# A change to a kernel

A Trainium2 kernel in raw Bass. Each change is traced through the code before it is run; then its result is given, and at the end why.

## The inputs

From the reference program:

~~~python
kernel_name = 'mk_adj_preln_d2_adj_512_3db684'
~~~

The reference program's inputs, by name, type and shape:

~~~text
x: float32 [4096, 512]
adj: float32 [4096, 4096]
L0_gnn_W: float32 [8, 512, 64]
L0_gnn_a_origin: float32 [8, 64]
L0_gnn_a_dst: float32 [8, 64]
L1_gnn_Wks: float32 [8, 512, 64]
L1_gnn_Wqs: float32 [8, 512, 64]
L1_gnn_Wvs: float32 [8, 512, 64]
L1_gnn_Wo: float32 [8, 64, 512]
~~~

## The kernel

This version passes the check below. Parts that the changes do not touch are left out, as marked.

~~~python
import concourse.bass as bass
from concourse import mybir
from contextlib import ExitStack
F32 = mybir.dt.float32
BF16 = mybir.dt.bfloat16
# ... lines 6 to 11 stand in the diff
RMAX = bass.bass_isa.ReduceOp.max
P = 128
N = 4096
D = 512
H = 8
HD = D // H
NT = N // P
FC = D // P
PAIRS = H // 2
BLK = 512
NB = N // BLK
TB = BLK // P
CH = 4
KC = NT // CH
CW = N // CH
# ... lines 27 to 30 left out
E_TOP = 16384.0
HEADROOM1 = 60.0
# ... lines 33 to 38 stand in the diff
OWN = (5, 9, 11, 15, 17, 19, 25, 29, 31)
SHARED = [k for k in range(N // P) if k not in OWN]
BLOCKED = -2.0 ** 120
KB = 1024
def graph_layers(nc, x, adj, w0, a_dst, wk, wq, wv, wo, out):
    ctx = ExitStack()
    with ctx:
        def sb(name, shape, dt):
            return ctx.enter_context(nc.sbuf_tensor(name, shape, dt))
        def sem(name):
            return ctx.enter_context(nc.semaphore(name))
        adjt_dram = nc.dram_tensor("adjt_dram", [NT, P, N], U8, kind="Internal").ap()
        x1_dram = nc.dram_tensor("x1_dram", [N, D], F32, kind="Internal").ap()
        w_dram = nc.dram_tensor("w_dram", [4, P, 2 * FC * D], FP16, kind="Internal").ap()
        q_dram = nc.dram_tensor("q_dram", [NB, PAIRS, P, 2 * BLK], FP16, kind="Internal").ap()
        nodes = sb("nodes", [P, NT, D], F32)
        wide = sb("wide", [P, 96 * KB // 4], F32)
        work = sb("work", [P, 45568 // 4], F32)
        def part(region, at, nbytes, dt):
            return region[:, at // 4:(at + nbytes) // 4].bitcast(dt)
# ... lines 59 to 62 left out
        prod = part(wide, 22 * KB, 4 * KB, F32).rearrange("p (b n) -> p b n", b=2)
        wf = part(wide, 28 * KB, 32 * KB, F32).rearrange("p (m n) -> p m n", m=4)
        wsplit = part(wide, 60 * KB, 32 * KB, FP16).rearrange("p (m s n) -> p m s n", m=4, s=2)
        emx = part(wide, 0, 96 * KB, BF16).rearrange("p (t s n) -> p t s n", t=NT, s=3)
        emx_pair = part(wide, 0, 96 * KB, FP16).rearrange("p (t s n) -> p t s n", t=NT, s=3)
        tall = part(work, 38 * KB, KB, F32).rearrange("p (t h) -> p t h", t=NT)
        expt = part(work, 39 * KB, KB, F32).rearrange("p (t h) -> p t h", t=NT)
        esplit = part(work, 40 * KB, 3 * KB // 2, BF16).rearrange("p (t s h) -> p t s h", t=NT, s=3)
# ... lines 71 to 81 stand in the diff
        wo_sb = part(work, 24 * KB, 8 * KB, FP16).rearrange("p (s c n) -> p s c n", s=2, c=FC)
        hd = part(work, 32 * KB, 4 * KB, F32).rearrange("p (b n) -> p b n", b=2)
        keys = part(wide, 0, 64 * KB, FP16).rearrange("p (s r n) -> p s r n", s=2, r=PAIRS)
        htd = part(wide, 64 * KB, 16 * KB, FP16).rearrange("p (b s c n) -> p b s c n", b=2, s=2, c=FC)
# ... lines 86 to 96 stand in the diff
        ot = part(work, 32 * KB, 8 * KB, F32).rearrange("p (r n) -> p r n", r=PAIRS)
        ot_pair = part(work, 32 * KB, 8 * KB, FP16).rearrange("p (r s n) -> p r s n", r=PAIRS, s=2)
        identf = sb("identf", [P, P], F32)
        identb = sb("identb", [P, P], BF16)
        headones = sb("headones", [P, P], BF16)
        onesf = sb("onesf", [P, P], F32)
# ... lines 103 to 109 stand in the diff
        mva = sb("mva", [P, TB, 2], F32)
        std = sb("std", [P, NT], F32)
        rstd = sb("rstd", [P, NT], F32)
        nmr = sb("nmr", [P, NT], F32)
        small = sb("small", [P, 60], F32)
        ext = sb("ext", [P, 2 * H + 1], F32)
        ext_all = sb("ext_all", [P, 2 * H + 1], F32)
# ... lines 117 to 125 left out
        bank = [ctx.enter_context(nc.psum_tensor(f"bank{i}", [P, BLK], F32)) for i in range(6, 8)]
        score = [ctx.enter_context(nc.psum_tensor(f"score{i}", [P, 2, BLK], F32)) for i in range(SB)]
        bank = [sc[:, e, :] for sc in score for e in range(2)] + [b[:, :] for b in bank]
        AHEAD = 2
        consts_ready, waits_passed = sem("consts_ready"), sem("waits_passed")
        zeroed = sem("zeroed")
        x_in = [sem(f"x_in{g}") for g in range(2 * AHEAD + 1)]
        w0_in, adst_in = sem("w0_in"), sem("adst_in")
        stats_done, aggr_done = sem("stats_done"), sem("aggr_done")
        std_done, rstd_done, nmr_done = sem("std_done"), sem("rstd_done"), sem("nmr_done")
        a_h, a_tr, a_ht, a_mm, a_mx = sem("a_h"), sem("a_tr"), sem("a_ht"), sem("a_mm"), sem("a_mx")
        mva_done = sem("mva_done")
        a_prod, a_t = sem("a_prod"), sem("a_t")
        a_mabs, b_seq, b_flag = sem("a_mabs"), sem("b_seq"), sem("b_flag")
        ext_done, ext_all_done = sem("ext_done"), sem("ext_all_done")
        tsub_done, exp_done = sem("tsub_done"), sem("exp_done")
        e_zero = sem("e_zero")
# ... lines 143 to 153 stand in the diff
        w_in, w_out = sem("w_in"), sem("w_out")
        w_abs, w_max, w_inv, w_scale, w_scaled, w_hi, w_lo = (sem(n) for n in ("w_abs", "w_max", "w_inv", "w_scale", "w_scaled", "w_hi", "w_lo"))
        d_ht_hi, d_alpha = sem("d_ht_hi"), sem("d_alpha")
        d_h, d_tr, d_ht, d_v, d_vout = (sem(n) for n in ("d_h", "d_tr", "d_ht", "d_v", "d_vout"))
        d_qk, d_hi, d_lo, d_sq, d_nrm, d_nmax = (sem(n) for n in ("d_qk", "d_hi", "d_lo", "d_sq", "d_nrm", "d_nmax"))
        q_out = [sem(f"q_out{r}") for r in range(PAIRS)]
        d_nm2, d_nm2_all, d_sprod, d_root, d_shift = (sem(n) for n in ("d_nm2", "d_nm2_all", "d_sprod", "d_root", "d_shift"))
        q_in = [sem(f"q_in{r}") for r in range(PAIRS)]
        mask_in = [sem(f"mask_in{c}") for c in range(CH)]
        s_ready, s_exp, p_masked, pv_done, den_done = (sem(n) for n in ("s_ready", "s_exp", "p_masked", "pv_done", "den_done"))
        divided, ot_high = sem("divided"), sem("ot_high")
        pool_added, sums_joined = sem("pool_added"), sem("sums_joined")
        o_copied, rden_done, ot_done, wo_done, out_ready = (sem(n) for n in ("o_copied", "rden_done", "ot_done", "wo_done", "out_ready"))
        xo_in = [sem(f"xo_in{b}") for b in range(2)]
        out_stored = [sem(f"out_stored{b}") for b in range(2)]
# ... lines 169 to 183 left out
        after = {20: 0, 22: 1, 26: 2, 28: 3}
# ... lines 185 to 191 left out
        assert all(at % TOGETHER == 1 for at, (kind, k) in enumerate(ring) if kind == "scores" and k % NT in OWN)
        def projected(g, idx, s):
# ... lines 194 to 199 stand in the diff
        @block.sync
        def _(sp):
# ... lines 202 to 209 stand in the diff
                                     w0[:, c * P:(c + 1) * P, :].rearrange("h p d -> p h d")).then_inc(w0_in, 16)
                    sp.dma_start(adst, a_dst.rearrange("(o h) d -> o (h d)", o=1).broadcast_to([P, D])).then_inc(adst_in, 16)
            for m, w in enumerate((wq, wk, wv, wo)):
                for c in range(FC):
                    if m == 3:
                        sp.dma_start(wf[:, m, c * D:(c + 1) * D], wo[2 * c:2 * c + 2, :, :].rearrange("h d n -> (h d) n")).then_inc(w_in, 16)
                        continue
                    sp.dma_start(wf[:, m, c * D:(c + 1) * D].rearrange("p (h d) -> p h d", h=H),
# ... lines 218 to 247 stand in the diff
                sp.wait_ge(w_lo, m + 1)
                sp.dma_start(w_dram[m, :, :], wsplit[:, m, :, :].rearrange("p s n -> p (s n)")).then_inc(w_out, 16)
            store_split(0)
            store_split(1)
            for c in range(CH):
# ... lines 253 to 294 stand in the diff
                settled(sp)
                sp.dma_start(q_dram[bass.ds(g, 1), r, :, :].rearrange("o p n -> (o p) n"),
                             qst[:, r, :, :].rearrange("p s n -> p (s n)")).then_inc(q_out[r], 16)
            def load_q(qb, r):
                sp.wait_ge(s_ready, STEPS * qb + NT * (r + 1))
                settled(sp)
                sp.dma_start(qs[r].rearrange("p s n -> p (s n)"),
                             q_dram[bass.ds(qb, 1), r, :, :].rearrange("o p n -> (o p) n")).then_inc(q_in[r], 16)
# ... lines 303 to 309 stand in the diff
                for r in range(PAIRS):
                    store_q(g, r)
# ... lines 312 to 323 left out
            def load_block(qb):
# ... lines 325 to 330 left out
                load_mask(qb, CH - 1)
            def load_x1(qb, r):
                sp.wait_ge(out_stored[r % 2], 16 * (2 * qb + r // 2 + 1))
                settled(sp)
                sp.dma_start(xo[:, r % 2, :], x1_dram[bass.ds(qb * BLK + r * P, P), :]).then_inc(xo_in[r % 2], 16)
# ... lines 336 to 342 stand in the diff
                store_out(qb, 0)
                load_x1(qb, 2)
# ... lines 345 to 348 left out
            for b in range(2):
                sp.sem_inc(out_stored[b], 16)
# ... lines 351 to 354 left out
            for b in range(2):
                sp.wait_ge(out_stored[b], 16 * (2 * NB + 1))
        @block.gpsimd
        def _(pool):
# ... lines 359 to 387 left out
            for qb in range(NB):
                for r in range(PAIRS):
                    pair = PAIRS * qb + r
                    for n in range(1, len(SHARED)):
                        k = r * NT + SHARED[n]
                        pool.wait_ge(p_masked, STEPS * (qb + 1) + k + 1)
                        if n == 1:
                            pool.wait_ge(sums_joined, pair + 1)
                            nc.gpsimd.tensor_tensor(pool_sum, prob[:, (shared_place(k) - 1) % PB, :, :],
                                                    prob[:, shared_place(k) % PB, :, :], ALU.add).then_inc(pool_added, 1)
                        else:
                            pool.wait_ge(pool_added, POOL_ADDS * (pair + 1) + n - 1)
                            nc.gpsimd.tensor_tensor(pool_sum, pool_sum, prob[:, shared_place(k) % PB, :, :], ALU.add).then_inc(pool_added, 1)
        @block.scalar
# ... lines 402 to 408 stand in the diff
                nc.scalar.activation(std[:, bass.ds(g * TB, TB)], mv[:, bass.ds(g * TB, TB), 1], ACT.Sqrt, bias=eps_c).then_inc(std_done, 1)
            def norm_a(g, j):
# ... lines 411 to 414 left out
                nc.scalar.activation(ha[:, j, :], nodes[:, bass.ds(t, 1), :].rearrange("p o d -> p (o d)"), ACT.Relu,
                                     bias=nmr[:, bass.ds(t, 1)], scale=rstd[:, bass.ds(t, 1)]).then_inc(a_h, 1)
            def block_a(g, more_stats, more, weights=()):
                if more_stats:
                    std_a(g + AHEAD)
                for j in range(TB):
# ... lines 421 to 423 left out
                    if weights:
                        m = weights[j // 2]
                        if j % 2 == 0:
                            act.wait_ge(w_scale, 1)
                            nc.scalar.activation(wf[:, m, :], wf[:, m, :], ACT.Copy, scale=wscale[:, m:m + 1]).then_inc(w_scaled, 1)
                        else:
                            act.wait_ge(w_scaled, m + 1)
                            nc.scalar.copy(wsplit[:, m, 0, :], wf[:, m, :]).then_inc(w_hi, 1)
# ... lines 432 to 454 stand in the diff
                    for j in range(TB):
                        norm_a(0, j)
            with act.Fori(0, AHEAD + 2) as g:
                block_a(g, True, True)
            block_a(AHEAD + 2, True, True, (0, 1))
# ... lines 460 to 466 stand in the diff
            act.wait_ge(w_out, 16 * 4)
            act.wait_ge(b_flag, 1)
            is_wide = act.value_load(wide_range[0:1, 0:1], min_val=0, max_val=1)
            with act.If(is_wide > 0):
                nc.scalar.activation(esplit[:, :, 0, :], expt, ACT.Copy, scale=E_TOP).then_inc(e_hi, 1)
                act.wait_ge(e_rest, 1)
                nc.scalar.copy(esplit[:, :, 1, :], erest).then_inc(e_mid, 1)
                for g in range(NB + 1):
                    if g < NB:
                        act.wait_ge(b_val, g + 1)
                        nc.scalar.copy(emx[:, g * TB:(g + 1) * TB, 0, :], nodes[:, g * TB:(g + 1) * TB, :]).then_inc(b_hi, 1)
                    if g >= 1:
                        act.wait_ge(b_rest, g)
                        nc.scalar.copy(emx[:, (g - 1) * TB:g * TB, 1, :], nodes[:, (g - 1) * TB:g * TB, :]).then_inc(b_mid, 1)
            with act.Else():
                nc.scalar.activation(esplit_pair[:, :, 0, :], expt, ACT.Copy, scale=E_TOP).then_inc(e_hi, 1)
# ... lines 483 to 491 stand in the diff
            def norm_tile(t, j):
                act.wait_ge(d_tr, t + 1)
                nc.scalar.activation(hd[:, j % 2, :], nodes[:, bass.ds(t, 1), :].rearrange("p o d -> p (o d)"), ACT.Relu,
# ... lines 495 to 500 stand in the diff
                for j in range(TB):
                    t = g * TB + j
                    if not last:
                        norm_tile(t + TB, j)
                    act.wait_ge(d_v, 2 + t + 1)
                    settled(act)
                    nc.scalar.activation(nodes[:, bass.ds(t, 1), :].rearrange("p o d -> p (o d)"), bank[2 + j % 2], ACT.Copy,
                                         scale=vscale[:, bass.ds(t, 1)]).then_inc(d_vout, 1)
# ... lines 509 to 521 left out
            act.sem_inc(o_copied, 1)
            def copy_attention(qb, r, first=False):
                if r == 0 and not first:
                    act.wait_ge(wo_done, TB * qb)
                act.wait_ge(pv_done, PB + STEPS * qb + (r + 1) * NT)
                nc.scalar.copy(ot[:, r, :], bank[6]).then_inc(o_copied, 1)
            def attention_high(qb, r):
                act.wait_ge(divided, PAIRS * qb + r + 1)
# ... lines 530 to 536 stand in the diff
                        continue
                    if k + LEAD in OWN:
                        flip(qb, k + LEAD)
                    act.wait_ge(s_ready, STEPS * (qb + 1) + k + 1)
                    sc = score[at % SB][:, :, :]
                    if k % NT in OWN:
# ... lines 543 to 546 left out
                        nc.scalar.activation(own_prob[place % OB], sc, ACT.Exp, bias=neg_shift, scale=alpha).then_inc(own_exp, 1)
                    nc.scalar.activation(sc, sc, ACT.Exp, bias=neg_shift, scale=alpha).then_inc(s_exp, 1)
# ... lines 549 to 562 left out
        def _(dve):
            for e in range(2):
                for f in range(2):
                    nc.vector.memset(headones[e * HD:(e + 1) * HD, f * HD:(f + 1) * HD], float(e == f)).then_inc(consts_ready, 1)
            dve.sem_inc(a_ht, 2)
# ... lines 568 to 574 stand in the diff
                    nc.vector.bn_stats(stats[:, j, :], nodes[:, bass.ds(t, 1), :].rearrange("p o d -> p (o d)")).then_inc(stats_done, 1)
                for j in range(TB):
                    t = g * TB + j
                    dve.wait_ge(stats_done, t + 1)
                    settled(dve)
                    nc.vector.bn_aggr(mva[:, j, :], stats[:, j, :]).then_inc(mva_done, 1)
                dve.wait_ge(mva_done, TB * (g + 1))
                nc.vector.tensor_copy(mv[:, bass.ds(g * TB, TB), :], mva[:, :, :]).then_inc(aggr_done, TB)
            def factors_a(g):
                cols = bass.ds(g * TB, TB)
                dve.wait_ge(std_done, g + 1)
                settled(dve)
                nc.vector.reciprocal(rstd[:, cols], std[:, cols]).then_inc(rstd_done, 1)
# ... lines 588 to 595 left out
            def logits_a(t, j):
# ... lines 597 to 602 left out
                nc.vector.tensor_reduce(tall[:, bass.ds(t, 1), :].rearrange("p o h -> p (o h)"),
                                        prod[:, j % 2, :].rearrange("p (h d) -> p h d", h=H), AX.X, ALU.add).then_inc(a_t, 1)
            def block_a(g, more_stats, more, weights=()):
                if more_stats:
                    stats_a(g + AHEAD)
                for j in range(TB):
                    t = g * TB + j
                    if more or j < 2:
# ... lines 611 to 614 left out
                                                apply_absolute_value=True).then_inc(w_abs, 1)
                    logits_a(t, j)
# ... lines 617 to 630 stand in the diff
                factors_a(g)
                if g == 0:
# ... lines 633 to 635 left out
            for g in range(AHEAD):
                dve.wait_ge(x_in[g + AHEAD], 16)
                block_a(g, True, True)
            dve.wait_ge(x_in[2 * AHEAD], 16 * (NB - 2 * AHEAD))
# ... lines 640 to 647 left out
            nc.vector.tensor_scalar(wscale, wscale, W_TOP, None, ALU.mult).then_inc(w_scale, 1)
            nc.vector.scalar_tensor_tensor(out=out_over, in0=wmax_all[:, 2:3], scalar=1.0 / (W_TOP * W_TOP),
# ... lines 650 to 656 stand in the diff
                dve.wait_ge(std_done, n)
                nc.vector.reciprocal(rstd[:, :], std[:, :]).then_inc(rstd_done, 1)
                dve.wait_ge(rstd_done, n)
                nc.vector.scalar_tensor_tensor(out=nmr[:, :], in0=mv[:, :, 0], scalar=-1.0, in1=rstd[:, :],
                                               op0=ALU.mult, op1=ALU.mult).then_inc(nmr_done, 1)
# ... lines 662 to 710 left out
            with dve.Else():
                weigh(0)
                dve.wait_ge(e_hi, 1)
                nc.vector.scalar_tensor_tensor(out=esplit_pair[:, :, 1, :], in0=expt, scalar=E_TOP, in1=esplit_pair[:, :, 0, :],
                                               op0=ALU.mult, op1=ALU.subtract).then_inc(e_low, 1)
# ... lines 716 to 719 left out
                    rest(g, emx_pair, emx_pair[:, g * TB:(g + 1) * TB, 1, :], b_low)
            dve.wait_ge(consts_ready, CONSTS)
# ... lines 722 to 732 stand in the diff
                nc.vector.reciprocal(rden8, den8).then_inc(c_rden, 1)
                dve.wait_ge(c_rden, 2 * t + 1)
                nc.vector.tensor_scalar(rden8, rden8, mx_over, None, ALU.mult).then_inc(c_rden, 1)
                dve.wait_ge(c_rden, 2 * t + 2)
                nc.vector.tensor_tensor(att0.rearrange("p (h d) -> p h d", h=H), bank[u].rearrange("p (h d) -> p h d", h=H),
# ... lines 738 to 760 stand in the diff
            dve.sem_inc(p_masked, STEPS)
            def copy_ht(g, j, u):
                t = g * TB + j
                dve.wait_ge(d_tr, 2 + t + 1)
                ht = bank[j % 2].rearrange("p (c n) -> p c n", c=FC)
# ... lines 766 to 840 left out
            def masks(qb, first):
                for at, (kind, k) in enumerate(ring):
# ... lines 843 to 846 left out
                    r, kt = k // NT, k % NT
                    if r == 0 and kt % KC == 0:
                        dve.wait_ge(mask_in[kt // KC], 16 * (qb + 1))
                    dve.wait_ge(s_exp, STEPS * qb + k + 1)
                    if kt in OWN:
                        add_own(qb, k, score[at % SB][:, :, :])
                    else:
                        place = shared_place(k)
                        used = shared_tile(place - PB)
                        if place >= PB or not first:
                            dve.wait_ge(pv_done, PB + STEPS * qb + used + 1)
# ... lines 858 to 864 stand in the diff
                            join(*done)
                        if kt in INVERT:
                            invert(*done, INVERT.index(kt))
                        if kt == DIVIDE:
                            divide(*done)
                        if kt == LOW:
# ... lines 871 to 879 left out
            for r in range(TB):
                add_x1(NB - 1, r, score[r % SB][:, 0, :])
        @block.tensor
        def _(pe):
# ... lines 884 to 890 stand in the diff
            pe.sem_inc(d_qk, 2)
            pe.sem_inc(d_nrm, 2)
            pe.sem_inc(s_ready, STEPS)
            def transpose_a(t, j):
                pe.wait_ge(a_h, t + 1)
                pe.wait_ge(a_ht, t + 1)
                for c in range(FC):
                    last = nc.tensor.transpose(bank[j % 2][:, c * P:(c + 1) * P], ha[:, j % TB, c * P:(c + 1) * P], identf[:, :])
                last.then_inc(a_tr, 1)
            def block_a(g, more):
                for j in range(TB):
# ... lines 902 to 906 left out
                    for c in range(FC):
                        last = nc.tensor.matmul(bank[2 + j % 2], hta[:, j % 2, c, :], w0_sb[:, c, :], start=c == 0, stop=c == FC - 1)
                    last.then_inc(a_mm, 1)
            transpose_a(0, 0)
            transpose_a(1, 1)
# ... lines 912 to 968 stand in the diff
                attend_all(emx, esplit, 3)
            with pe.Else():
                attend_all(emx_pair, esplit_pair, 2)
            def transpose_d(g, j):
# ... lines 973 to 975 left out
                for c in range(FC):
                    last = nc.tensor.transpose(bank[j % 2][:, c * P:(c + 1) * P], hd[:, j % 2, c * P:(c + 1) * P], identf[:, :])
                last.then_inc(d_tr, 1)
            def norm(g, idx):
                pe.wait_ge(d_sq, 4 + g * 8 + idx + 1)
                pe.wait_ge(d_nmax, g * 8 + idx + 1)
                nc.tensor.matmul(bank[6 + idx % 2], headones[:, :], sq[:, idx % 2, :], start=True, stop=True).then_inc(d_nrm, 1)
            def project(g, u, first_block, last_block):
                pe.wait_ge(d_ht, 2 + TB * (g + 1))
                for j in range(TB):
                    t = g * TB + j
                    pe.wait_ge(d_vout, t + 1)
                    for n, (hs, ws, c) in enumerate(PRODUCTS):
                        last = nc.tensor.matmul(bank[2 + j % 2], htd[:, u, hs, c, j * P:(j + 1) * P], wv_sb[:, ws, c, :],
# ... lines 990 to 995 left out
                for idx in range(8):
# ... lines 997 to 999 left out
                    for n, (ws, hs, c) in enumerate(PRODUCTS):
                        last = nc.tensor.matmul(bank[4 + idx % 2], w[:, ws, c, pair * P:(pair + 1) * P], htd[:, u, hs, c, :],
# ... lines 1002 to 1025 left out
            def scores(qb, k, buf):
                r, kt = k // NT, k % NT
                if kt == 0:
                    pe.wait_ge(q_in[r], 16 * (qb + 1))
                for n, (ks, s) in enumerate(((0, 0), (0, 1), (1, 0))):
                    for e in range(2):
                        rows = slice(e * HD, (e + 1) * HD)
                        last = nc.tensor.matmul(score[buf][:, e, :], keys[rows, ks, r, kt * P:(kt + 1) * P],
                                                qs[r][rows, s, :], start=n == 0, stop=n == 2 and kt not in OWN)
                if kt not in OWN:
                    last.then_inc(s_ready, 1)
            def block_out(qb, k, buf):
                r, kt = k // NT, k % NT
                if r == 0:
                    pe.wait_ge(flipped, len(OWN) * qb + OWN.index(kt) + 1)
                    settled(pe)
# ... lines 1042 to 1048 stand in the diff
                for n, (os, ws, c) in enumerate(PRODUCTS):
                    last = nc.tensor.matmul(score[buf][:, 0, :], ot_pair[:, c, os, r * P:(r + 1) * P], wo_sb[:, ws, c, :],
                                            start=n == 0, stop=n == len(PRODUCTS) - 1)
                last.then_inc(wo_done, 1)
            def values(qb, k):
                r, kt = k // NT, k % NT
                if kt == 0:
# ... lines 1056 to 1063 left out
                for e in range(2):
                    last = nc.tensor.matmul(bank[6][e * HD:(e + 1) * HD, :],
# ... lines 1066 to 1068 left out
            def denominators(qb, r):
                pe.wait_ge(ot_done, PAIRS * qb + r + 1)
                pe.wait_ge(sums_joined, 1 + PAIRS * qb + r + 1)
                for e in range(2):
                    last = nc.tensor.matmul(bank[7][e * HD:(e + 1) * HD, :], onesf[:, 0:HD], own_sum[:, e, :], start=True, stop=True)
# ... lines 1074 to 1087 left out
            def gather(qb, first, at):
                kind, k = ring[at]
                if kind != "scores" or at < 0 and first:
                    return
                of = qb if at >= 0 else qb - 1
                values(of, k)
                if k % NT == SUM_UP and k > NT:
                    denominators(of, k // NT - 1)
                elif k == SUM_UP and not first:
                    denominators(of - 1, PAIRS - 1)
# ... lines 1098 to 1133 left out
~~~

## The check

Each version is built for the chip and then run in the instruction-level simulator with its race detector on. The run must end, and the outputs must be finite and agree with the reference within bounds. A version can fail by a data race, a semaphore race, a deadlock, NaN or inf, wrong values, a read of memory that it has not written, or a refusal by the build. The simulator fills memory that was never written with NaN and refuses most reads of bytes that still belong to an earlier tile.

## Change 1, to the kernel above

~~~diff
--- before.py
+++ after.py
@@ -6,6 +6,7 @@
 FP16 = mybir.dt.float16
 FP8 = mybir.dt.float8e4
 U8 = mybir.dt.uint8
+U16 = mybir.dt.uint16
 ALU = mybir.AluOpType
 ACT = mybir.ActivationFunctionType
 AX = mybir.AxisListType
@@ -33,6 +34,8 @@
 W_TOP = 64.0
 EDGE = 2.0
 EDGE_BYTE = 64
+AB = 3
+HALVES = 2
 SB = 3
 PB = 4
 OB = 2
@@ -71,11 +74,14 @@
         esplit_pair = part(work, 40 * KB, 3 * KB // 2, FP16).rearrange("p (t s h) -> p t s h", t=NT, s=3)
         erest = part(work, 42 * KB, KB, F32).rearrange("p (t h) -> p t h", t=NT)
         adjf = part(work, 0, 16 * KB, F32).rearrange("p (c n) -> p c n", c=CH)
-        adjb = part(work, 16 * KB, 8 * KB, BF16).rearrange("p (c n) -> p c n", c=CH)
-        adjt = part(work, 24 * KB, 8 * KB, FP8).rearrange("p (b n) -> p b n", b=2)
-        adjt_bytes = part(work, 24 * KB, 8 * KB, U8).rearrange("p (b n) -> p b n", b=2)
-        xt = part(work, 32 * KB, 4 * KB, F32).rearrange("p (b n) -> p b n", b=2)
-        att0 = part(work, 36 * KB, 2 * KB, F32)
+        edges = part(work, 16 * KB, 4 * KB, BF16).rearrange("p (b n) -> p b n", b=2)
+        packed = part(work, 20 * KB, 4 * KB, U16).rearrange("p (s n) -> p s n", s=HALVES)
+        turned = part(work, 24 * KB, 12 * KB, U16).rearrange("p (b g n) -> p b g n", b=AB, g=NT // 2)
+        turned_bytes = part(work, 24 * KB, 12 * KB, U8).rearrange("p (b n) -> p b n", b=AB)
+        adjt_bytes = part(work, 24 * KB, 12 * KB, U8).rearrange("p (b g n w) -> p b g n w", b=AB, g=NT // 2, w=2)
+        adjt = part(work, 24 * KB, 12 * KB, FP8).rearrange("p (b g n w) -> p b g n w", b=AB, g=NT // 2, w=2)
+        xt = part(work, 36 * KB, 4 * KB, F32).rearrange("p (b n) -> p b n", b=2)
+        att0 = part(work, 42 * KB, 2 * KB, F32)
         wq_sb = part(work, 0, 8 * KB, FP16).rearrange("p (s c n) -> p s c n", s=2, c=FC)
         wk_sb = part(work, 8 * KB, 8 * KB, FP16).rearrange("p (s c n) -> p s c n", s=2, c=FC)
         wv_sb = part(work, 16 * KB, 8 * KB, FP16).rearrange("p (s c n) -> p s c n", s=2, c=FC)
@@ -86,11 +92,12 @@
         qst = part(wide, 80 * KB, 8 * KB, FP16).rearrange("p (r s n) -> p r s n", r=PAIRS, s=2)
         sq = part(wide, 88 * KB, 2 * KB, BF16).rearrange("p (b n) -> p b n", b=2)
         norm_max = part(wide, 90 * KB, 4 * NB * 8, F32)
-        mask = part(wide, 64 * KB, 16 * KB, U8).rearrange("p (t k n) -> p t k n", t=TB, k=NT)
+        mask_all = part(wide, 64 * KB, 16 * KB, U8).rearrange("p (t k n) -> p t k n", t=TB, k=NT)
+        mask = part(wide, 64 * KB, 16 * KB, U8).rearrange("p (t g n w) -> p t g n w", t=TB, g=NT // 2, w=2)
         qs = [part(wide, at * KB, 2 * KB, FP16).rearrange("p (s n) -> p s n", s=2) for at in (92, 94, 80, 82)]
         own_prob = [part(wide, at * KB, 4 * KB, F32).rearrange("p (h n) -> p h n", h=2) for at in (84, 88)]
         prob = part(work, 0, PB * 4 * KB, F32).rearrange("p (b h n) -> p b h n", b=PB, h=2)
-        mask_float = part(wide, 64 * KB, 16 * KB, FP8).rearrange("p (t k n) -> p t k n", t=TB, k=NT)
+        mask_float = part(wide, 64 * KB, 16 * KB, FP8).rearrange("p (t g n w) -> p t g n w", t=TB, g=NT // 2, w=2)
         pool_sum = part(work, 16 * KB, 4 * KB, F32).rearrange("p (h n) -> p h n", h=2)
         own_sum = part(work, 20 * KB, 4 * KB, F32).rearrange("p (h n) -> p h n", h=2)
         xo = part(work, 40 * KB, 4 * KB, F32).rearrange("p (b n) -> p b n", b=2)
@@ -103,7 +110,6 @@
         loops = sb("loops", [P, P], U8)
         blocker = part(work, 44 * KB, 256, BF16)
         vscale = part(work, 44 * KB + 256, 128, F32)
-        diag = sb("diag", [P, 2, P], U8)
         stats = sb("stats", [P, TB, 6], F32)
         mv = sb("mv", [P, NT, 2], F32)
         mv1 = sb("mv1", [P, 2, 2], F32)
@@ -143,11 +149,12 @@
         e_hi, e_rest, e_mid, e_low = (sem(n) for n in ("e_hi", "e_rest", "e_mid", "e_low"))
         b_val, b_hi, b_rest, b_mid, b_low = (sem(n) for n in ("b_val", "b_hi", "b_rest", "b_mid", "b_low"))
         adj_in = [sem(f"adj_in{c}") for c in range(CH)]
-        c_cast, c_tr, c_adjt, c_mm, c_acc = (sem(n) for n in ("c_cast", "c_tr", "c_adjt", "c_mm", "c_acc"))
+        c_cast, c_pack, c_first, c_mm, c_acc = (sem(n) for n in ("c_cast", "c_pack", "c_first", "c_mm", "c_acc"))
+        turned_in = [[sem(f"turned_in{b}_{s}") for s in range(HALVES)] for b in range(AB)]
         blocker_ready, flipped, own_exp = sem("blocker_ready"), sem("flipped"), sem("own_exp")
-        loops_ready, diag_made, diag_out = sem("loops_ready"), sem("diag_made"), [sem(f"diag_out{u}") for u in range(2)]
+        loops_ready, looped = sem("loops_ready"), sem("looped")
         xt_in = [sem(f"xt_in{u}") for u in range(2)]
-        adjt_out = [sem(f"adjt_out{u}") for u in range(2)]
+        adjt_out = [sem(f"adjt_out{b}") for b in range(AB)]
         c_den, c_rden, c_att, c_x1, c_stat, c_aggr = (sem(n) for n in ("c_den", "c_rden", "c_att", "c_x1", "c_stat", "c_aggr"))
         x1_out, c_mv = sem("x1_out"), sem("c_mv")
         wq_in, wk_in, wv_in, wo_in = (sem(n) for n in ("wq_in", "wk_in", "wv_in", "wo_in"))
@@ -194,6 +201,9 @@
             if idx < PAIRS:
                 return keys[:, s, idx, bass.ds(g * BLK, BLK)]
             return qst[:, idx - PAIRS, s, :]
+        x_rows = x.rearrange("(a p b) d -> a b p d", p=P, b=2)
+        adj_rows = adj.rearrange("(a p b) n -> a b p n", p=P, b=2)
+        out_rows = out.rearrange("(a p b) d -> a b p d", p=P, b=2)
         def settled(engine):
             engine.sem_inc(waits_passed, 1)
         block = ctx.enter_context(nc.Block())
@@ -202,8 +212,8 @@
             for r in range(PAIRS):
                 sp.sem_inc(q_out[r], 16)
             for g in range(NB):
-                sp.dma_start(nodes[:, g * TB:(g + 1) * TB, :],
-                             x[g * BLK:(g + 1) * BLK, :].rearrange("(t p) d -> p t d", p=P)).then_inc(x_in[min(g, 2 * AHEAD)], 16)
+                sp.dma_start(nodes[:, g * TB:(g + 1) * TB, :].rearrange("p (a b) d -> p a b d", b=2),
+                             x[g * BLK:(g + 1) * BLK, :].rearrange("(a p b) d -> p a b d", p=P, b=2)).then_inc(x_in[min(g, 2 * AHEAD)], 16)
                 if g == 0:
                     for c in range(FC):
                         sp.dma_start(w0_sb[:, c, :].rearrange("p (h d) -> p h d", h=H),
@@ -218,30 +228,20 @@
                                  w[:, c * P:(c + 1) * P, :].rearrange("h p d -> p h d")).then_inc(w_in, 16)
             def load_adj(n, c):
                 sp.wait_ge(c_cast, CH * n + c + 1)
-                settled(sp)
-                sp.dma_start(adjf[:, c, :], adj[bass.ds(n * P, P), c * CW:(c + 1) * CW]).then_inc(adj_in[c], 16)
-            def load_x(t, u):
+                sp.dma_start(adjf[:, c, :], adj_rows[n // 2, n % 2, :, c * CW:(c + 1) * CW]).then_inc(adj_in[c], 16)
+            def load_x(t):
+                if t == 1:
+                    sp.wait_ge(b_val, NB)
+                    sp.wait_ge(e_hi, 1)
+                    sp.wait_ge(e_low, 1)
                 sp.wait_ge(c_x1, t + 1)
-                settled(sp)
-                sp.dma_start(xt[:, u, :], x[bass.ds(t * P, P), :]).then_inc(xt_in[u], 16)
-            for u in range(2):
-                sp.sem_inc(adjt_out[u], 16)
-                sp.sem_inc(diag_out[u], 16)
-            def store_adjt(n, u):
-                sp.wait_ge(c_adjt, CH + CH * (n + 1))
-                settled(sp)
-                sp.dma_start(adjt_dram[bass.ds(n, 1), :, :].rearrange("o p n -> (o p) n"), adjt_bytes[:, u, :]).then_inc(adjt_out[u], 16)
-            def store_diag(n, u, i):
-                sp.wait_ge(adjt_out[u], 16 * (i + 2))
-                settled(sp)
-                sp.wait_ge(diag_made, 2 + n + 1)
-                settled(sp)
-                sp.dma_start(adjt_dram[bass.ds(n, 1), :, bass.ds(n * P, P)].rearrange("o p n -> (o p) n"), diag[:, u, :]).then_inc(diag_out[u], 16)
+                sp.dma_start(xt[:, t % 2, :], x_rows[t // 2, t % 2, :, :]).then_inc(xt_in[t % 2], 16)
+            def store_adjt(n):
+                sp.wait_ge(looped, n + 1)
+                sp.dma_start(adjt_dram[n, :, :], turned_bytes[:, n % AB, :]).then_inc(adjt_out[n % AB], 16)
             def store_x1(t):
                 sp.wait_ge(c_x1, 2 + t + 1)
-                settled(sp)
-                sp.dma_start(x1_dram[bass.ds(t * P, P), :],
-                             nodes[:, bass.ds(t, 1), :].rearrange("p o d -> p (o d)")).then_inc(x1_out, 16)
+                sp.dma_start(x1_dram[t * P:(t + 1) * P, :], nodes[:, t, :]).then_inc(x1_out, 16)
             for c in range(CH):
                 load_adj(0, c)
             def store_split(m):
@@ -253,42 +253,32 @@
                 load_adj(1, c)
             store_split(2)
             store_split(3)
-            for c in range(CH):
-                load_adj(2, c)
-            load_x(0, 0)
-            store_adjt(0, 0)
-            def rows_done(i, u, more):
-                t = 2 * i + u
-                load_x(t + 1, 1 - u)
-                if more:
+            for n in range(2, AB + 1):
+                for c in range(CH):
+                    load_adj(n, c)
+            load_x(0)
+            load_x(1)
+            for t in range(NT):
+                store_adjt(t)
+                if t + AB + 1 < NT:
                     for c in range(CH):
-                        load_adj(t + 3, c)
-                store_adjt(t + 1, 1 - u)
-                store_diag(t, u, i)
+                        load_adj(t + AB + 1, c)
                 store_x1(t)
-            with sp.Fori(0, NT // 2 - 2) as i:
-                for u in range(2):
-                    rows_done(i, u, True)
-            rows_done(NT // 2 - 2, 0, True)
-            rows_done(NT // 2 - 2, 1, False)
-            load_x(NT - 1, 1)
-            store_adjt(NT - 1, 1)
-            for u in range(2):
-                store_diag(NT - 2 + u, u, NT // 2 - 1)
-            store_x1(NT - 2)
-            store_x1(NT - 1)
+                if t + 2 < NT:
+                    load_x(t + 2)
             def load_split(dst, m, s):
                 sp.dma_start(dst.rearrange("p s c n -> p (s c n)"), w_dram[m, :, :]).then_inc(s, 16)
             sp.wait_ge(w_out, 16 * 4)
             sp.wait_ge(c_cast, CH + CH * NT)
             load_split(wq_sb, 0, wq_in)
             load_split(wk_sb, 1, wk_in)
-            sp.wait_ge(c_tr, CH + CH * NT)
+            for b in range(AB):
+                for h in range(HALVES):
+                    sp.wait_ge(turned_in[b][h], 16 * ((NT - 1 - b) // AB + 1))
             load_split(wv_sb, 2, wv_in)
             sp.wait_ge(c_mm, 2 + NT)
-            for u in range(2):
-                sp.wait_ge(adjt_out[u], 16 * (NT // 2 + 1))
-                sp.wait_ge(diag_out[u], 16 * (NT // 2 + 1))
+            for b in range(AB):
+                sp.wait_ge(adjt_out[b], 16 * ((NT - 1 - b) // AB + 1))
             load_split(wo_sb, 3, wo_in)
             def store_q(g, r):
                 sp.wait_ge(d_lo, 2 + g * 8 + PAIRS + r + 1)
@@ -303,7 +293,7 @@
             def load_mask(qb, c):
                 sp.wait_ge(p_masked, STEPS * qb + STEPS - NT + KC * (c + 1))
                 settled(sp)
-                sp.dma_start(mask[:, :, c * KC:(c + 1) * KC, :].rearrange("p t k n -> p t (k n)"),
+                sp.dma_start(mask_all[:, :, c * KC:(c + 1) * KC, :].rearrange("p t k n -> p t (k n)"),
                              adjt_dram[bass.ds(qb * TB, TB), :, c * CW:(c + 1) * CW].rearrange("t p n -> p t n")
                              ).then_inc(mask_in[c], 16)
             with sp.Fori(0, NB - 1) as g:
@@ -336,7 +326,7 @@
             def store_out(qb, r):
                 sp.wait_ge(out_ready, TB * qb + r + 1)
                 settled(sp)
-                sp.dma_start(out[bass.ds(qb * BLK + r * P, P), :], xo[:, r % 2, :]).then_inc(out_stored[r % 2], 16)
+                sp.dma_start(out_rows[bass.ds(qb * (TB // 2) + r // 2, 1), r % 2, :, :].rearrange("o p d -> (o p) d"), xo[:, r % 2, :]).then_inc(out_stored[r % 2], 16)
             def finish_block(qb):
                 load_x1(qb, 0)
                 load_x1(qb, 1)
@@ -402,7 +392,6 @@
         def _(act):
             act.wait_ge(consts_ready, CONSTS)
             act.sem_inc(a_mx, 2)
-            act.sem_inc(c_adjt, CH)
             def std_a(g):
                 act.wait_ge(aggr_done, TB * (g + 1))
                 settled(act)
@@ -432,23 +421,16 @@
                     act.wait_ge(a_mm, 2 + t + 1)
                     settled(act)
                     nc.scalar.copy(nodes[:, bass.ds(t, 1), :].rearrange("p o d -> p (o d)"), bank[2 + j % 2]).then_inc(a_mx, 1)
-                    if not more:
-                        if j == 0:
-                            act.wait_ge(c_mm, 1)
-                            act.wait_ge(diag_made, 1)
-                            act.wait_ge(adjt_out[0], 16)
-                        adjt_piece(0, 0, j)
-            def adjt_piece(n, u, c):
-                act.wait_ge(c_tr, CH + CH * n + c + 1)
-                settled(act)
-                nc.scalar.activation(adjt[:, u, c * CW:(c + 1) * CW], bank[4 + c].bitcast(BF16), ACT.Copy,
-                                     saturate=False).then_inc(c_adjt, 1)
-            def adjt_tile(n, u, i):
-                act.wait_ge(c_mm, n + 1)
-                act.wait_ge(diag_made, n + 1)
-                act.wait_ge(adjt_out[u], 16 * (i + 1))
-                for c in range(CH):
-                    adjt_piece(n, u, c)
+                    if not more and j < HALVES:
+                        turn(0, j)
+            def turn(n, h):
+                b = n % AB
+                act.wait_ge(c_pack, CH * n + CH // HALVES * (h + 1))
+                if n >= AB:
+                    act.wait_ge(c_mm, 2 + n - AB + 1)
+                    act.wait_ge(adjt_out[b], 16 * (n // AB))
+                per = NT // 2 // HALVES
+                nc.scalar.dma_start(turned[:, b, h * per:(h + 1) * per, :], packed[:, h, :], transpose=True).then_inc(turned_in[b][h], 16)
             for g in range(AHEAD):
                 std_a(g)
                 if g == 0:
@@ -460,7 +442,8 @@
             block_a(AHEAD + 3, True, True, (2, 3))
             block_a(NB - 2, False, True)
             block_a(NB - 1, False, False)
-            adjt_tile(1, 1, 0)
+            for h in range(HALVES):
+                turn(1, h)
             act.wait_ge(tsub_done, 1)
             nc.scalar.activation(expt, tall, ACT.Exp, bias=room_c).then_inc(exp_done, 1)
             act.wait_ge(exp_done, 1)
@@ -483,9 +466,9 @@
                 for g in range(NB):
                     act.wait_ge(b_val, g + 1)
                     nc.scalar.copy(emx_pair[:, g * TB:(g + 1) * TB, 0, :], nodes[:, g * TB:(g + 1) * TB, :]).then_inc(b_hi, 1)
-            with act.Fori(1, NT // 2) as i:
-                for u in range(2):
-                    adjt_tile(2 * i + u, u, i)
+            for n in range(2, NT):
+                for h in range(HALVES):
+                    turn(n, h)
             act.wait_ge(c_mv, NT)
             nc.scalar.activation(std[:, :], mv[:, :, 1], ACT.Sqrt, bias=eps_c).then_inc(std_done, 1)
             act.sem_inc(d_vout, 2)
@@ -495,6 +478,7 @@
                                      bias=nmr[:, bass.ds(t, 1)], scale=rstd[:, bass.ds(t, 1)]).then_inc(d_h, 1)
             act.wait_ge(nmr_done, NB + 1)
             act.wait_ge(x1_out, 16 * NT)
+            act.wait_ge(adjt_out[AB - 1], 16 * (NT // AB))
             for j in range(TB):
                 norm_tile(j, j)
             def project(g, last):
@@ -530,7 +514,7 @@
                 nc.scalar.copy(ot_pair[:, r, 0, :], bank[7]).then_inc(ot_high, 1)
             def flip(qb, kt):
                 act.wait_ge(mask_in[kt // KC], 16 * (qb + 1))
-                nc.scalar.activation(mask[:, :, kt, :], mask[:, :, kt, :], ACT.Copy, bias=float(EDGE_BYTE), scale=-1.0).then_inc(flipped, 1)
+                nc.scalar.activation(mask[:, :, kt // 2, :, kt % 2], mask[:, :, kt // 2, :, kt % 2], ACT.Copy, bias=float(EDGE_BYTE), scale=-1.0).then_inc(flipped, 1)
             def exps(qb, first):
                 for at, (kind, k) in enumerate(ring):
                     if kind == "output":
@@ -568,7 +552,6 @@
             dve.sem_inc(c_cast, CH)
             dve.sem_inc(c_acc, 2)
             dve.sem_inc(c_x1, 2)
-            dve.sem_inc(diag_made, 2)
             def stats_a(g):
                 for j in range(TB):
                     t = g * TB + j
@@ -617,14 +600,30 @@
                     if j == 0 and more_stats:
                         factors_a(g + AHEAD)
                     if not more:
-                        cast_piece(1, j)
-            def cast_piece(n, c):
+                        edges_of(1, j)
+                        if j:
+                            pack(1, j - 1)
+                if not more:
+                    pack(1, CH - 1)
+            def edges_of(n, c):
                 dve.wait_ge(adj_in[c], 16 * (n + 1))
-                dve.wait_ge(c_tr, CH * n + c + 1)
-                nc.vector.tensor_scalar(adjb[:, c, :], adjf[:, c, :], 0.0, EDGE, ALU.is_gt, ALU.mult).then_inc(c_cast, 1)
-            def cast_tile(n):
+                if CH * n + c >= 2:
+                    dve.wait_ge(c_pack, CH * n + c - 1)
+                nc.vector.tensor_scalar(edges[:, c % 2, :], adjf[:, c, :], 0.0, float(EDGE_BYTE), ALU.is_gt, ALU.mult).then_inc(c_cast, 1)
+            def pack(n, c):
+                h, at = c // (CH // HALVES), c % (CH // HALVES)
+                if n and at == 0:
+                    dve.wait_ge(turned_in[(n - 1) % AB][h], 16 * ((n - 1) // AB + 1))
+                dve.wait_ge(c_cast, CH + CH * n + c + 1)
+                pairs = edges[:, c % 2, :].rearrange("p (n w) -> p n w", w=2)
+                nc.vector.scalar_tensor_tensor(out=packed[:, h, at * (CW // 2):(at + 1) * (CW // 2)], in0=pairs[:, :, 1], scalar=256.0,
+                                               in1=pairs[:, :, 0], op0=ALU.mult, op1=ALU.add).then_inc(c_pack, 1)
+            def pack_tile(n):
                 for c in range(CH):
-                    cast_piece(n, c)
+                    edges_of(n, c)
+                    if c:
+                        pack(n, c - 1)
+                pack(n, CH - 1)
             for g in range(AHEAD):
                 dve.wait_ge(x_in[g], 16)
                 stats_a(g)
@@ -650,7 +649,7 @@
                                            in1=wmax_all[:, 3:4], op0=ALU.mult, op1=ALU.mult).then_inc(w_inv, 1)
             with dve.Fori(AHEAD + 2, NB - AHEAD) as g:
                 block_a(g, True, True)
-            cast_tile(0)
+            pack_tile(0)
             block_a(NB - 2, False, True)
             block_a(NB - 1, False, False)
             def norm_factors(n):
@@ -722,11 +721,12 @@
             nc.vector.tensor_scalar(blocker[:, :], identb[:, :], BLOCKED, None, ALU.mult).then_inc(blocker_ready, 1)
             nc.vector.tensor_scalar(loops[:, :], identf[:, :], float(EDGE_BYTE), None, ALU.mult).then_inc(loops_ready, 1)
             dve.wait_ge(loops_ready, 1)
-            def finish_tile(t, u, i):
-                dve.wait_ge(c_adjt, CH + CH * (t + 1))
-                dve.wait_ge(diag_out[u], 16 * (i + 1))
-                settled(dve)
-                nc.vector.tensor_tensor(diag[:, u, :], adjt_bytes[:, u, bass.ds(t * P, P)], loops[:, :], ALU.max).then_inc(diag_made, 1)
+            def set_loops(t):
+                dve.wait_ge(c_first, t + 1)
+                own = adjt_bytes[:, t % AB, t // 2, :, t % 2]
+                nc.vector.tensor_tensor(own, own, loops[:, :], ALU.max).then_inc(looped, 1)
+            def finish_tile(t):
+                u = t % 2
                 dve.wait_ge(c_mm, 2 + t + 1)
                 nc.vector.tensor_reduce(den8, bank[2 + u][:, 0:3 * H].rearrange("p (s h) -> p h s", s=3), AX.X, ALU.add).then_inc(c_den, 1)
                 dve.wait_ge(c_den, t + 1)
@@ -738,23 +738,26 @@
                                         rden8.rearrange("p (h o) -> p h o", o=1).broadcast_to([P, H, HD]),
                                         ALU.mult).then_inc(c_acc, 1)
                 dve.wait_ge(c_acc, 2 + t + 1)
-                dve.wait_ge(xt_in[u], 16 * (i + 1))
-                row = nodes[:, bass.ds(t, 1), :].rearrange("p o d -> p (o d)")
+                dve.wait_ge(xt_in[u], 16 * (t // 2 + 1))
+                row = nodes[:, t, :]
                 nc.vector.tensor_tensor(row, att0, xt[:, u, :], ALU.add).then_inc(c_x1, 1)
                 dve.wait_ge(c_x1, 2 + t + 1)
-                settled(dve)
                 nc.vector.bn_stats(stats[:, u, :], row).then_inc(c_stat, 1)
                 dve.wait_ge(c_stat, t + 1)
-                settled(dve)
                 nc.vector.bn_aggr(mv1[:, u, :], stats[:, u, :]).then_inc(c_aggr, 1)
                 dve.wait_ge(c_aggr, t + 1)
-                nc.vector.tensor_copy(mv[:, bass.ds(t, 1), :].rearrange("p o d -> p (o d)"), mv1[:, u, :]).then_inc(c_mv, 1)
-            with dve.Fori(0, NT // 2 - 1) as i:
-                for u in range(2):
-                    cast_tile(2 * i + u + 2)
-                    finish_tile(2 * i + u, u, i)
-            for u in range(2):
-                finish_tile(NT - 2 + u, u, NT // 2 - 1)
+                nc.vector.tensor_copy(mv[:, t, :], mv1[:, u, :]).then_inc(c_mv, 1)
+            set_loops(0)
+            set_loops(1)
+            pack_tile(2)
+            pack_tile(3)
+            finish_tile(0)
+            for t in range(1, NT):
+                if t > 1:
+                    set_loops(t)
+                if t + AB < NT:
+                    pack_tile(t + AB)
+                finish_tile(t)
             dve.sem_inc(d_ht, 2)
             dve.sem_inc(d_lo, 2)
             dve.sem_inc(d_nmax, 2)
@@ -858,7 +861,7 @@
                         dve.wait_ge(pool_added, POOL_ADDS * (PAIRS * qb + used // NT + 1) + max(SHARED.index(used % NT), 1))
                         nc.vector.tensor_tensor(prob[:, place % PB, :, :].rearrange("p h (t n) -> p h t n", t=TB),
                                                 score[at % SB][:, :, :].rearrange("p h (t n) -> p h t n", t=TB),
-                                                mask[:, :, kt, :].unsqueeze(1).broadcast_to([P, 2, TB, P]), ALU.mult).then_inc(p_masked, 1)
+                                                mask[:, :, kt // 2, :, kt % 2].unsqueeze(1).broadcast_to([P, 2, TB, P]), ALU.mult).then_inc(p_masked, 1)
                     if r or not first:
                         done = (qb, r - 1) if r else (qb - 1, PAIRS - 1)
                         if kt == JOIN:
@@ -884,7 +887,6 @@
             pe.wait_ge(consts_ready, CONSTS)
             pe.sem_inc(a_tr, TB)
             pe.sem_inc(a_mm, 2)
-            pe.sem_inc(c_tr, CH)
             pe.sem_inc(c_mm, 2)
             pe.sem_inc(d_tr, 2)
             pe.sem_inc(d_v, 2)
@@ -912,57 +914,46 @@
             pe.wait_ge(w0_in, 16 * FC)
             with pe.Fori(0, NB - 1) as g:
                 block_a(g, True)
-            def transpose_adj(n, c):
-                pe.wait_ge(c_cast, CH + CH * n + c + 1)
-                pe.wait_ge(c_adjt, CH * n + c + 1)
-                for k in range(KC):
-                    last = nc.tensor.transpose(bank[4 + c].bitcast(BF16)[:, k * P:(k + 1) * P], adjb[:, c, k * P:(k + 1) * P], identb[:, :])
-                last.then_inc(c_tr, 1)
-            for c in range(CH):
-                transpose_adj(0, c)
             block_a(NB - 1, False)
-            for c in range(CH):
-                transpose_adj(1, c)
             pe.wait_ge(e_low, 1)
             pe.wait_ge(e_zero, 1)
-            def gather(u, k, emx_parts, e_parts, parts):
-                first, last_k = k == 0, k == NT - 1
-                w = adjt[:, u, k * P:(k + 1) * P]
+            def gather(t, k, first, last_k, emx_parts, e_parts, parts):
+                u = t % 2
+                w = adjt[:, t % AB, k // 2, :, k % 2]
                 for s in range(parts):
                     nc.tensor.matmul(bank[u], w, emx_parts[:, k, s, :], start=first and s == 0, stop=last_k and s == parts - 1)
                 return nc.tensor.matmul(bank[2 + u][:, 0:3 * H], w, e_parts[:, k, :, :].rearrange("p s h -> p (s h)"),
                                         start=first, stop=last_k)
+            def turned_there(t, h):
+                pe.wait_ge(turned_in[t % AB][h], 16 * (t // AB + 1))
             def attend_two(*how):
                 pe.wait_ge(c_acc, 2)
-                pe.wait_ge(c_adjt, CH + CH * 2)
                 for g in range(NB):
                     pe.wait_ge(b_low, g + 1)
-                    for u in range(2):
+                    for t in range(2):
+                        if g % (NB // HALVES) == 0:
+                            turned_there(t, g // (NB // HALVES))
                         for k in range(g * TB, (g + 1) * TB):
-                            last = gather(u, k, *how)
+                            last = gather(t, k, k == 0, k == NT - 1, *how)
+                            if k == 1:
+                                last.then_inc(c_first, 1)
                         if g == NB - 1:
                             last.then_inc(c_mm, 1)
-                            if u == 0:
-                                for c in range(CH):
-                                    transpose_adj(2, c)
-            def attend(t, u, last_tile, *how):
+            def attend(t, *how):
                 pe.wait_ge(c_acc, t + 1)
-                for c in range(CH):
-                    pe.wait_ge(c_adjt, CH + CH * t + c + 1)
-                    settled(pe)
-                    for k in range(c * KC, (c + 1) * KC):
-                        last = gather(u, k, *how)
-                    if c == CH - 1:
-                        last.then_inc(c_mm, 1)
-                    if not last_tile:
-                        transpose_adj(t + 1, c)
+                for h in range(HALVES):
+                    turned_there(t, h)
+                a = t // 2
+                order = [2 * a, 2 * a + 1] + [k for k in range(NT) if k // 2 != a]
+                for n, k in enumerate(order):
+                    last = gather(t, k, n == 0, n == NT - 1, *how)
+                    if n == 1:
+                        last.then_inc(c_first, 1)
+                last.then_inc(c_mm, 1)
             def attend_all(*how):
                 attend_two(*how)
-                with pe.Fori(1, NT // 2 - 1) as i:
-                    for u in range(2):
-                        attend(2 * i + u, u, False, *how)
-                attend(NT - 2, 0, False, *how)
-                attend(NT - 1, 1, True, *how)
+                for t in range(2, NT):
+                    attend(t, *how)
             pe.wait_ge(b_flag, 1)
             is_wide = pe.value_load(wide_range[0:1, 0:1], min_val=0, max_val=1)
             with pe.If(is_wide > 0):
@@ -1042,7 +1033,7 @@
                 for e in range(2):
                     for f in range(2):
                         cols = slice(f * HD, (f + 1) * HD)
-                        last = nc.tensor.matmul(score[buf][cols, e, :], blocker[:, cols], mask_float[:, :, kt, :], start=False, stop=True)
+                        last = nc.tensor.matmul(score[buf][cols, e, :], blocker[:, cols], mask_float[:, :, kt // 2, :, kt % 2], start=False, stop=True)
                 last.then_inc(s_ready, 1)
             def output(qb, r, buf):
                 pe.wait_ge(ot_done, 1 + PAIRS * (qb + 1))
~~~

### Trace

1. The diff, in order.
- It adds `U16`, `AB`=3 and `HALVES`=2.
- Work region: `adjb`/`adjt` become `edges` (16-20K), `packed` (20-24K) and `turned` (24-36K, three slots). `xt` moves to 36-40K and `att0` to 42-44K.
- `mask`/`mask_float` gain a byte index `w`; `mask_all` keeps the flat view. `diag` goes.
- Semaphores: `c_tr`, `c_adjt`, `diag_*` go; `c_pack`, `c_first`, `turned_in[3][2]`, `looped` and three `adjt_out` come.
- Rows of x, adj and out are permuted as `(a p b)`.
- SP loops are unrolled, with new waits before the weight loads.
- ACT issues DMA transposes (`turn`) and gains a wait before `hd`.
- DVE packs byte pairs and sets loops in place.
- PE loses its adjacency transposes and reorders `gather`.

2. Layout. Does one 16-bit transpose put each byte in its place? `packed[n, m]` holds column 2m in the low byte and 2m+1 in the high byte. Chunk c goes to half c//2 at (c%2)*512, so m runs over 2048 values. After the transpose, `turned[p,g,n]` holds columns 256g+2p and 256g+2p+1. Tile k=2g+w, partition p, is node 256g+2p+w under `(a p b)`. That matches `adjt[:, b, k // 2, :, k % 2]`. `x_rows`, `adj_rows`, `out_rows` and the initial nodes load all use this order. `x1_dram` is written and read by tile in the same internal order.

3. Values. `edges` is 0 or 64, exact in bf16. 64*256+64=16448 is exact in fp32 and fits uint16. Byte 64 as fp8 e4 is 2.0, the old `EDGE`. The loop byte is also 64, and `flip` computes 64 minus the byte.

4. Transpose legality. The Trainium skill's DMA page wants HWDGE, a 2-byte dtype, an SBUF destination, partitions in multiples of 16 and 32-byte alignment. `nc.scalar.dma_start(..., transpose=True)` is on ACT, with uint16, 128 partitions and offsets that are multiples of 2 KB. Input is [128,1024], output [128,8,128]. That page also warns of corruption between two transposing streams; every printed transposing DMA is issued from ACT, so there is one stream. Whether the builder accepts the 3-D output is not shown.

5. `edges` and `packed` reuse. `edges_of(1,0)` waits `c_pack`≥3, and pack index 2 was the last reader of slot 0. `edges_of(31,3)` waits 126, and index 125 was the reader. `pack(1,0)` waits `turned_in[0][0]`≥16; `pack(4,0)` waits `turned_in[0][0]`≥32, which is turn(3). Packs at `at`=1 follow that wait on the same engine. The RAW on `edges` is held by `c_cast`≥CH+CH*n+c+1.

6. Slots. turn(3,h) waits `c_mm`≥3 (tile 0 gathered: 2+1) and `adjt_out[0]`≥16. turn(31) has b=1 and waits `c_mm`≥31 (tile 28) and `adjt_out[1]`≥160, ten stores (tiles 1,4,...,28). Each `turned_in[b][h]` has one DMA in flight, since the next turn follows a `c_mm` whose gathers waited on the previous one, and a `c_pack` behind DVE's wait. `adjt_out[b]` stores are likewise serialized through `looped`.

7. Startup deadlock? DVE in the last `block_a`: at j=1, `pack(1,0)` needs turn(0,0), which ACT issues at its j=0 after the copy, with `c_pack`≥2 already met by `pack_tile(0)`. At j=3, `pack(1,2)` needs turn(0,1), issued at ACT j=1 with `c_pack`≥4, also met. No cycle there.
SP then stands at `load_adj(3,c)`, needing `edges_of(2,c)` behind `set_loops(0)` and `set_loops(1)`. Those need `c_first` 1 and 2, from k=1 gathers of tiles 0 and 1, which need `b_low`, turn(0) and turn(1). DVE has finished `rest` by then, so this opens.

8. Middle and end. For DVE at t: `set_loops(t)` needs attend(t), whose `c_acc`≥t+1 comes from finish_tile(t-2). `pack_tile(t+3)` needs `load_adj(t+3)` from SP trip t-1, after `store_adjt(t-1)`, and turn(t+2), which needs tile t-1 gathered and stored. All are earlier events. `finish_tile(1)` needs `xt_in[1]`≥16 from `load_x(1)`. SP trip 31 has no loads left. Closed for t=1, 2, 3 and 31.

9. In-place loops: can DVE write what PE still reads? In `attend_two`, `c_first` is attached at k==1, after both bytes of group 0 for that tile. In `attend` the order starts with 2a and 2a+1 and signals at n==1. Later gathers touch other groups. The store waits `looped`. PSUM groups live in banks u and 2+u, start at n==0 and end at n==31, so the reorder keeps the flags right.

10. Work overlaps. `xt[1]` covers 38-40K, which is `tall` and `expt`. `load_x(1)` waits `b_val`≥NB, `e_hi` and `e_low`; the printed narrow-path reads of `expt` carry those increments, while `weigh`'s body is left out. `att0` covers `erest` (42-43K); DVE writes it only after `c_mm`, and PE waited `e_low`, which belongs to the last split part. The left-out lines hide that wide-path chain. `blocker` starts at 44K, clear of `att0`.

11. Phase D. `wv_sb` over `edges`/`packed`: waits of 11, 11 and 10 turns, matching tiles 0..30, 1..31 and 2..29. `wo_sb` (24-32K): `c_mm`≥34 and all stores. `hd` (32-36K) is exactly slot 2: ACT waits `adjt_out[2]`≥160, ten stores, and `c_mv` covers the gathers. `load_mask` follows SP's `adjt_out` waits, replacing the diag ones. Banks 4 to 7 lose a user and gain none.

12. Is the mask flip now interleaved with its neighbours a race? `flip(5)` writes odd bytes of group 2, and DVE reads kt=4's even bytes. The bytes are disjoint. The old `mask[:, :, kt, :]` was already four separated runs inside one another's bounding span, which speaks for a precise overlap test but does not prove byte precision. PE's own-tile read waits `flipped`, and DVE never multiplies by an OWN mask.

13. Other operands. The stationary fp8 slice has step 2 over 128 columns and the moving `mask_float` has step 2; both are single-byte elements, which may start anywhere. `load_mask` copies 1024 bytes, four whole groups, matching kt//KC. Removed `settled` calls sit in code now unrolled with constant waits. SBUF falls by `diag`.

14. Weighing. No wrong count, missing order or bad index was found. The riskiest new access is the in-place `set_loops` write beside PE's reads, closed by `dve.wait_ge(c_first, t + 1)` with the 2a, 2a+1 order. Remaining doubts are the builder's acceptance of the 3-D transpose and the race detector's view of byte-interleaved masks. A pass is forecast.

Verdict before the run: it passes the check (chance of passing: 77 in 100).

### Result

The version passed the check. It also gave the right result on a Trainium2 chip.

## Why change 1 passed

A near version failed with a data race:

~~~text
RaceCondition: Single-core race (core 0)
WRITE(work) without proper synchronization with prior op READ(work) which is DVE instruction #201, but this WRITE is only synchronized with DVE instructions through #199.
Prior Instruction I-7347 : DVE TensorScalarPtr wait:S[c_cast]>=5 out=[dt.uint16@work_set+10240:[[22784, 128], [1, 512]]] in=[dt.bfloat16@work_set+8193:[[22784, 128], [2, 512]], 256, dt.bfloat16@work_set+8192:[[22784, 128], [2, 512]]] op0=AluOpType.mult reverse0=False op1=AluOpType.add reverse1=False apply_transpose=False is_tensor_scalar_addr=False is_scalar_tensor_tensor=True is_tensor_tensor_scan=False negate_second_output=False  update:S[c_pack]++1
[cut]
~~~

From that version to this one:

~~~diff
--- before.py
+++ after.py
@@ -608,4 +608,6 @@
             def edges_of(n, c):
                 dve.wait_ge(adj_in[c], 16 * (n + 1))
+                if CH * n + c >= 2:
+                    dve.wait_ge(c_pack, CH * n + c - 1)
                 nc.vector.tensor_scalar(edges[:, c % 2, :], adjf[:, c, :], 0.0, float(EDGE_BYTE), ALU.is_gt, ALU.mult).then_inc(c_cast, 1)
             def pack(n, c):
~~~

The place where the near version broke is the two-slot `edges` buffer. `edges_of(n, c)` writes `edges[:, c % 2, :]`, and `pack` of piece `CH * n + c - 2` was the last reader of that slot. `dve.wait_ge(c_pack, CH * n + c - 1)` demands exactly that pack's completion, since `c_pack` rises once per pack from 0.

The near version lacks only this wait and its `if`. Its message names the prior reader I-7347: `wait:S[c_cast]>=5` is CH+0+0+1. Its inputs at bf16 elements 8192 and 8193 are byte 16384, slot 0 of `edges`. Its output at uint16 element 10240 is byte 20480, the start of `packed`. That is `pack(0, 0)`. The write is not named; it is likely `edges_of(0, 2)`, which here waits `c_pack`≥1.

The rule comes from the message: the checker takes program order on DVE as no order between a read and a later overwrite. The Trainium skill's Vector page denies same-engine safety only for a read after a write; it gives no measurement for this overwrite after a read. Whether the near version would harm a chip was not run. The old `cast_piece` was held by `dve.wait_ge(c_tr, CH * n + c + 1)`; the change removed that wait with the PE transposes.

The trace in hindsight. The forecast was right. Step 5 decided it: `edges_of(1,0)` waits 3, covering pack index 2, and `edges_of(31,3)` waits 126, covering index 125; both recount correctly. It skipped the first reuse, `edges_of(0,2)` with `c_pack`≥1, where the near version was caught. Step 14 ranked the `set_loops` write as riskiest; the passing run accepts it with its wait in place, and no run shown drops that wait. The result settles that the builder accepts the three-dimensional transpose output, that the race detector accepts the byte-interleaved masks, and that the chip's result was right. Step 10 left the wide-path chain over `erest` on hidden lines, and whether the run took that path is not shown.

To carry over. When a change replaces a cross-engine handoff by two DVE instructions sharing a double buffer, check that the removed wait on the reader is replaced by a wait or an explicit drain that shows the second instruction complete, starting at the first reuse of a slot.
